# A change to a kernel

A Trainium2 kernel in raw Bass. Each change is traced through the code before it is run; then its result is given, and at the end why.

## The inputs

The reference program's inputs, by name, type and shape:

~~~text
L0_attn_h: float32 [2, 1024, 512]
L0_attn_Wq_c: float32 [512, 128]
L0_attn_Wq_up: float32 [128, 2048]
L0_attn_Wk: float32 [512, 128]
L0_attn_Wv: float32 [512, 128]
L0_attn_W_comp: float32 [8192, 128]
L0_attn_q_norm_w: float32 [128]
L0_attn_k_norm_w: float32 [128]
L0_attn_sink: float32 [16]
L0_attn_Wg: float32 [4, 512, 512]
L0_attn_Wo: float32 [2048, 512]
L0_ffn_wq_gate: int32 [1408, 512]
L0_ffn_s_gate: float32 [1408]
L0_ffn_wq_up: int32 [1408, 512]
L0_ffn_s_up: float32 [1408]
L0_ffn_wq_down: int32 [512, 1408]
L0_ffn_s_down: float32 [512]
L0_c: float32 [2, 512]
L0_wmod: float32 [512, 3072]
~~~

## The kernel

This version passes the check below. Parts that the changes do not touch are left out, as marked.

~~~python
from contextlib import ExitStack
import concourse.bass as bass
from concourse import mybir
F32 = mybir.dt.float32
F32R = mybir.dt.float32r
U32 = mybir.dt.uint32
I32 = mybir.dt.int32
ALU = mybir.AluOpType
ACT = mybir.ActivationFunctionType
AX = mybir.AxisListType
P = 128
BATCH, SEQ, C = 2, 1024, 512
KC = C // P
TILES = BATCH * SEQ // P
# ... lines 15 to 22 left out
GPT = H // HG
GROUPS = TILES * GPT
# ... lines 25 to 27 left out
INTER = 512
HID = 1408
# ... lines 30 to 35 stand in the diff
K_PERSIST = K_SIGN + 2
K_ROPE = K_PERSIST
# ... lines 38 to 41 left out
def since(value):
    return not isinstance(value, int) or value > 0
def token_rows(x, tile):
# ... lines 45 to 51 stand in the diff
        bank = [whole.enter_context(nc.psum_tensor(f"bank{i}", [P, 512], F32)) for i in range(8)]
        x_mid = nc.dram_tensor("x_mid", [TILES * P, C], F32, kind="Internal").ap()
        dram = lambda name, shape: nc.dram_tensor(name, shape, F32, kind="Internal").ap()
        q_parts = dram("q_parts", [TILES, P, 2, P])
# ... lines 56 to 68 stand in the diff
        row = sb(whole, "row", [P, BATCH, C])
        csil = sb(whole, "csil", [P, KC, BATCH])
        with ExitStack() as attn:
            kons = sb(attn, "kons", [P, K_PERSIST])
            low = kons[:, K_LOW:K_LOW + P]
# ... lines 74 to 84 left out
            ga = sb(attn, "ga", [P, BATCH, C])
# ... lines 86 to 88 left out
            with ExitStack() as scope:
                fold_block(nc, scope, sb, bank, Wg, Wo, wmod, Wq_up, table, csil, ident, fold, ga, wup, sumsel, rowsel,
                           s_down, modT2, row, arena)
# ... lines 92 to 109 stand in the diff
        nc.clear_and_free_semaphores(made)
        nc.all_engine_barrier()
    scope.callback(give_back)
    def sem(name):
        made.append(nc.alloc_semaphore(prefix + name))
        return made[-1]
    return sem
def project_block(nc, scope, sb, bank, x_tok, Wq_c, Wk, Wv, W_comp, q_w, k_w, sink, cond, wmod, table,
                  kons, ident, csil, arena, q_parts, k_parts, v_parts, ck_parts, ckT, qw_col, sinkb, sink_r, sink_f, sink_g):
    sem = semaphores(nc, scope)
    KV = 2 * D
    STORES = 2 * 16
    RING = 4
    ccol = sb(scope, "ccol", [P, KC, BATCH])
    mod_w = sb(scope, "mod_w", [P, KC, C])
    modT = sb(scope, "modT", [P, 2 * KC, BATCH])
# ... lines 126 to 129 left out
    xs = arena[:, 0:2 * CHUNK * C].rearrange("p (s t c) -> p s t c", s=2, t=CHUNK)
# ... lines 131 to 135 left out
    hT = sb(scope, "hT", [P, 2, KC, TILES, P], F32R)
# ... lines 137 to 158 left out
    table_in, cond_in, w_in, mod_in, small_in = map(sem, (
# ... lines 160 to 172 left out
    block = scope.enter_context(nc.Block())
# ... lines 174 to 176 left out
    def _(sp):
# ... lines 178 to 229 left out
    def _(act):
# ... lines 231 to 240 left out
        for h in range(HG):
            act.dma_start(sink_r[32 * h:32 * h + 32, :],
                          sink.rearrange("(g h) -> h g", h=HG)[h].partition_broadcast(32),
                          allow_slow_non_contiguous=True).then_inc(small_in, 16)
# ... lines 245 to 255 left out
        def channels(c, b):
            act.wait_ge(hT_mm, c + 1)
            for k in range(KC):
                if c:
                    act.wait_ge(h_lo, KC * (c - 1) + k + 1)
                for out in (hT[:, 0, k, c * CHUNK:(c + 1) * CHUNK].rearrange("p t n -> p (t n)"), hfull[:, k]):
                    act.activation(out, bank[k][:], ACT.Identity, scale=modT[:, KC + k, b:b + 1],
                                   bias=modT[:, k, b:b + 1]).then_inc(h_hi, 1)
        def query_key_value(c, b):
# ... lines 265 to 271 left out
            for t in range(CHUNK):
                act.activation(ksq[:], bank[5 + t // 2][:, (t % 2) * KV:(t % 2) * KV + D], ACT.Square,
                               accum_out=kss[:, t:t + 1]).then_inc(k_sq, 1)
# ... lines 275 to 326 left out
    def _(dve):
# ... lines 328 to 346 left out
        def channels_low(c):
            for k in range(KC):
                dve.wait_ge(h_hi, 2 * (KC * c + k) + 2)
                at = hT[:, :, k, c * CHUNK:(c + 1) * CHUNK].rearrange("p a t n -> p a (t n)")
# ... lines 351 to 417 left out
    def _(pool):
# ... lines 419 to 460 left out
    def _(pe):
        pe.wait_ge(mod_in, 32)
        pe.wait_ge(csil_done, 1)
        for n in range(2 * KC):
            for k in range(KC):
                cols = (shift_w, mod_w[:])[n // KC][:, k, (n % KC) * P:(n % KC + 1) * P]
# ... lines 467 to 470 left out
        def transpose(c):
            pe.wait_ge(z_done, CHUNK * (c + 1))
            if since(c):
                pe.wait_ge(h_hi, 2 * KC * c)
            for k in range(KC):
                for t in range(CHUNK):
                    last = pe.transpose(bank[k][:, t * P:(t + 1) * P], xs[:, c % 2, t, k * P:(k + 1) * P], ident)
            last.then_inc(hT_mm, 1)
# ... lines 479 to 516 left out
        PER = P // M
        def comp(r, first, final):
            for s in range(RING):
                pe.wait_ge(comp_lo, RING * r + (s + 1))
                at = bass.ds((r * RING + s) * PER, PER)
# ... lines 522 to 540 left out
def fold_block(nc, scope, sb, bank, Wg, Wo, wmod, Wq_up, table, csil, ident, fold, ga, wup, sumsel, rowsel,
               s_down, modT2, row, arena):
    sem = semaphores(nc, scope)
# ... lines 544 to 558 left out
    up_in, sel_in, sel_done, up_hi, up_lo, row_step = map(sem, (
        "wup_in", "sel_in", "sel_done", "up_hi", "up_lo", "row_step"))
    block = scope.enter_context(nc.Block())
    wg_rows = Wg.rearrange("g f i -> (g f) i")
    @block.sync
    def _(sp):
        def load_mod(n):
            sp.dma_start(mod_w[n], wmod[:, (2 + n) * C:(3 + n) * C].rearrange("(k p) n -> p k n", p=P)).then_inc(m_in, 16)
        for g in range(G):
            if g:
                sp.wait_ge(o_lo, g)
            sp.dma_start(raw_o[:], Wo[g * INTER:(g + 1) * INTER, :].rearrange("(k p) n -> p k n", p=P)).then_inc(o_in, 16)
            if g:
                sp.wait_ge(gT_mm, g)
            sp.dma_start(raw_g[:], wg_rows[g * HG * D:(g + 1) * HG * D, :].rearrange("(k p) i -> p k i", p=P)
                         ).then_inc(g_in, 16)
            if g == 0:
                sp.dma_start(raw_up[:], Wq_up).then_inc(up_in, 16)
            elif g < 3:
                load_mod(g - 1)
        sp.wait_ge(gT_mm, G)
        load_mod(2)
        sp.wait_ge(o_lo, G)
        load_mod(3)
        sp.wait_ge(up_lo, 1)
        sp.dma_start(sdrow, s_down.partition_broadcast(P)).then_inc(m_in, 16)
        sp.dma_start(selraw, table[:, K_SUMSEL:K_ROWSEL]).then_inc(sel_in, 16)
        sp.wait_ge(sel_done, 1)
        sp.dma_start(selraw, table[:, K_ROWSEL:K_ALL]).then_inc(sel_in, 16)
    @block.tensor
    def _(pe):
        def transpose(g):
            pe.wait_ge(g_in, 16 * (g + 1))
            if g:
                pe.wait_ge(gT_lo, g)
            for i in range(IK):
                for f in range(HG):
                    last = pe.transpose(bank[i][:, f * P:(f + 1) * P], raw_g[:, f, i * P:(i + 1) * P], ident)
            last.then_inc(gT_mm, 1)
# ... lines 598 to 620 left out
        for q in range(2 * KC):
            for k in range(KC):
                cols = mod_w[1 + q // KC][:, k, (q % KC) * P:(q % KC + 1) * P]
# ... lines 624 to 626 left out
    def _(act):
# ... lines 628 to 656 left out
    def _(dve):
        def wg_low(g):
            for i in range(IK):
                dve.wait_ge(gT_hi, IK * g + (i + 1))
                last = dve.tensor_tensor(wgT[:, g % 2, 1, i], bank[i][:], wgT[:, g % 2, 0, i].bitcast(F32), ALU.subtract)
            last.then_inc(gT_lo, 1)
        wg_low(0)
        dve.wait_ge(up_hi, 1)
        dve.tensor_tensor(wup[:, 1], raw_up[:], wup[:, 0].bitcast(F32), ALU.subtract).then_inc(up_lo, 1)
        for g in range(G):
            for f in range(HG):
                if f == HG - 1 and g + 1 < G:
                    wg_low(g + 1)
                dve.wait_ge(f_hi, HG * g + (f + 1))
                dve.tensor_tensor(fold[:, g * HG + f, 1], bank[4 + f][:], fold[:, g * HG + f, 0].bitcast(F32),
                                  ALU.subtract).then_inc(f_lo, 1)
        dve.wait_ge(up_lo, 1)
        dve.wait_ge(mod_mm, 1)
        gate_steps(dve, bank[0:2], sign, mag, ga, mod_step)
        dve.wait_ge(mod_mm, 2)
        gate_steps(dve, bank[2:4], sign, mag, row, row_step)
        dve.wait_ge(m_in, 5 * 16)
        for b in range(BATCH):
            dve.tensor_tensor(row[:, b], row[:, b], sdrow, ALU.mult)
    @block.gpsimd
    def _(pool):
        for g in range(G):
            pool.wait_ge(o_hi, g + 1)
            pool.tensor_tensor(wo[:, g % 2, 1], raw_o[:], wo[:, g % 2, 0].bitcast(F32), ALU.subtract).then_inc(o_lo, 1)
        for n, selector in enumerate((sumsel, rowsel)):
            pool.wait_ge(sel_in, 16 * (n + 1))
            pool.tensor_copy(selector[:].rearrange("p h n -> p (h n)"), selraw).then_inc(sel_done, 1)
def repeat_rows(act, csil, silu_rows, done):
    for b in range(BATCH):
        last = act.activation(silu_rows[:, b], csil[:, :, b:b + 1].broadcast_to([P, KC, P]), ACT.Copy)
    last.then_inc(done, 1)
def gate_steps(dve, bank, sign, mag, gate, step):
    for b in range(BATCH):
        dve.tensor_scalar(sign, bank[b][:], 0.0, 2.0, ALU.is_ge, ALU.mult).then_inc(step, 1)
        dve.tensor_scalar(mag, bank[b][:], -1.0, None, ALU.mult).then_inc(step, 1)
        dve.wait_ge(step, 5 * b + 2)
        dve.tensor_scalar(sign, sign, -1.0, None, ALU.add).then_inc(step, 1)
        dve.scalar_tensor_tensor(mag, bank[b][:], 0.25, mag, ALU.max, ALU.max).then_inc(step, 1)
        dve.wait_ge(step, 5 * b + 4)
        dve.tensor_tensor(gate[:, b], sign, mag, ALU.mult).then_inc(step, 1)
# ... lines 702 to 708 stand in the diff
    rope_st = sb(scope, "rope_st", [P, 2, P])
    k_st = sb(scope, "k_st", [P, 2, 2, 2, P], F32R)
# ... lines 711 to 737 left out
    rec_odd = sb(scope, "rec_odd", [P, P])
    sink_f_odd = sb(scope, "sink_f_odd", [P, GPT])
# ... lines 740 to 746 stand in the diff
    names += [f"{n}{slot}" for n in ("q_in", "rope_in", "k_in", "v_in", "c_in", "x_in", "x_out") for slot in range(2)]
    s = {n: sem("a_" + n) for n in names}
    block = scope.enter_context(nc.Block())
    Q, T, SD, SPV, CC, O, RB, Y = bank
    BODIES = GROUPS // UNROLL
    PROLOGUE = 1
    DEPTH = 5
    class At:
        def __init__(self, m, r, lag):
# ... lines 756 to 758 left out
            self.live = not isinstance(m, int) or 0 <= m * UNROLL + self.c < GROUPS
# ... lines 760 to 762 left out
            return self.m * (UNROLL // GPT) + self.c // GPT
        def tiles(self, back=0):
# ... lines 765 to 771 stand in the diff
                if g.live:
                    operation(g)
# ... lines 774 to 782 stand in the diff
        if since(count):
            engine.wait_ge(s[name], count)
    @block.tensor
    def _(pe):
        def three(out, pairs, start=True, stop=True):
            n = len(pairs)
            for q, (lhs, rhs) in enumerate(pairs):
# ... lines 790 to 793 left out
        def query(g):
            wait(pe, f"q_in{g.tile_slot}", g.loaded())
            wait(pe, "q_sc", g.n(1))
            cols = slice(g.j * WG, (g.j + 1) * WG)
# ... lines 798 to 857 left out
        def compressed_scores(g):
            wait(pe, "q32_out", g.n())
# ... lines 860 to 865 left out
        def transpose_compressed(g):
            wait(pe, "c_nrm", g.n())
            ahead = At(g.m, g.c + 1, 0)
            if ahead.live:
                wait(pe, "q32_out", ahead.n())
            for pair in range(2):
# ... lines 872 to 881 stand in the diff
            wait(act, "exped", g.n())
            wait(act, "pv_mm", g.n(2))
            act.activation(pp[:, g.slot, WHOLE, 0], prob[:, g.slot], ACT.Copy).then_inc(s["p_hi"], 1)
        def squares(g):
            wait(act, "q_mm", g.n())
            wait(act, "q_ms", g.n(2))
            for h in range(HG):
                last = act.activation(sq[:, h], Q[:, h * D:(h + 1) * D], ACT.Square, accum_out=ss[:, g.slot, h:h + 1])
            last.then_inc(s["q_sq"], 1)
        def compressed_high(g):
            wait(act, "cT_mm", g.n())
            wait(act, "cv_mm", g.n(2))
            act.activation(pcT[:, g.slot, 0], T[:, 0:2 * P], ACT.Copy).then_inc(s["cT_hi"], 1)
# ... lines 895 to 898 left out
        def denominator(g):
            wait(act, "sm_mm", g.n())
            wait(act, "rec_st", g.n(1))
            act.activation(den[:], RB[:, 0:P], ACT.Identity, scale=sink_f[:, g.j:g.j + 1],
                           bias=sink_g[:, g.j:g.j + 1]).then_inc(s["den_st"], 1)
# ... lines 904 to 910 left out
        def reciprocal_high(g):
# ... lines 912 to 914 left out
            act.activation(rec_hi[:], rec[:], ACT.Copy, scale=sink_f[:, g.j:g.j + 1]).then_inc(s["r_hi"], 1)
# ... lines 916 to 922 left out
        def query_out(g):
            wait(act, "qT_mm", g.n())
            wait(act, "cc_mm", g.n(1))
            wait(act, "qT_lo", g.n(1))
            act.activation(q32[:], T[:], ACT.Copy, scale=qw_col[:, 0:1]).then_inc(s["q32_out"], 1)
        def query_high(g):
# ... lines 929 to 940 stand in the diff
            wait(dve, "cc_mm", g.n())
            wait(dve, "c_sub", g.n(4))
            mask = kons[:, bass.ds(K_CMASK + (g.tile() % TPB) * NB, NB)].unsqueeze(1).broadcast_to([P, HG, NB])
            dve.scalar_tensor_tensor(logits[:, g.j, :, 0:NB], CC[:, 0:2 * P].rearrange("p (h n) -> p h n", h=HG),
                                     SCALE, mask, ALU.mult, ALU.add).then_inc(s["c_log"], 1)
        def query_low(g):
            wait(dve, "qT_hi", g.n())
            dve.tensor_tensor(qT[:, g.slot, 1], q32[:], qT[:, g.slot, 0].bitcast(F32),
                              ALU.subtract).then_inc(s["qT_lo"], 1)
        def compressed_max(g):
            wait(dve, "c_log", g.n())
            wait(dve, "c_sub", g.n(2))
            dve.tensor_reduce(cmx[:, g.slot], logits[:, g.j], AX.X, ALU.max).then_inc(s["c_max"], 1)
# ... lines 954 to 975 left out
        def merge(g):
# ... lines 977 to 979 left out
            up = kons[:, K_UP:K_UP + P].bitcast(U32).unsqueeze(1).broadcast_to([P, HG, P])
# ... lines 981 to 1000 left out
        def tile_out(g):
            if g.j == GPT - 1:
                wait(dve, "wp_mm", g.n())
                wait(dve, "x_done", g.tile())
                dve.tensor_tensor(y_t[:], Y[:], ga[:, bass.ds(g.tile() // TPB, 1), :].rearrange("p b c -> p (b c)"),
                                  ALU.mult).then_inc(s["y_st"], 1)
        def masked_low(g):
            wait(dve, "p_lo", g.n())
            dve.tensor_tensor(pp[:, g.slot, MASKED, 1].rearrange("p (h n) -> p h n", h=HG),
                              pp[:, g.slot, WHOLE, 1].bitcast(F32).rearrange("p (h n) -> p h n", h=HG),
                              low.unsqueeze(1).broadcast_to([P, HG, P]), ALU.mult).then_inc(s["pm_lo"], 1)
        def divide(g):
# ... lines 1013 to 1015 left out
            dve.tensor_tensor(ao[:], o_sb[:], RB[:], ALU.mult).then_inc(s["ao1"], 1)
# ... lines 1017 to 1026 stand in the diff
            wait(pool, "p_hi", g.n())
            pool.tensor_tensor(pp[:, g.slot, MASKED, 0].rearrange("p (h n) -> p h n", h=HG),
                               pp[:, g.slot, WHOLE, 0].bitcast(F32).rearrange("p (h n) -> p h n", h=HG),
                               low.unsqueeze(1).broadcast_to([P, HG, P]), ALU.mult).then_inc(s["pm_hi"], 1)
        def rsqrt(g):
            wait(pool, "q_ms", g.n())
            pool.tensor_tensor(rq[:, g.slot], rq[:, g.slot], exponent[:], ALU.pow).then_inc(s["q_rs"], 1)
        def compressed_less_max(g):
# ... lines 1035 to 1037 left out
            pool.tensor_tensor(cs[:, g.slot], logits[:, g.j], cmx[:, g.slot].unsqueeze(2).broadcast_to([P, HG, NB + 1]),
                               ALU.subtract).then_inc(s["c_sub"], 1)
        def rotate(g):
            wait(pool, "q_sc", g.n())
            wait(pool, "q_rope", g.n(1))
# ... lines 1043 to 1047 left out
            pool.tensor_tensor(ropb[:, :, HALF:], x[:, :, 0:HALF], over(3 * HALF, HALF), ALU.mult).then_inc(s["q_r1"], 1)
            wait(pool, "q_r1", g.n(1, 3) + 2)
            pool.tensor_tensor(x[:, :, 0:2 * HALF], x[:, :, 0:2 * HALF], over(0, 2 * HALF), ALU.mult).then_inc(s["q_r1"], 1)
            wait(pool, "q_r1", g.n(per=3))
            pool.tensor_tensor(x[:, :, 0:2 * HALF], x[:, :, 0:2 * HALF], ropb[:], ALU.add).then_inc(s["q_rope"], 1)
        def probs_low(g):
            wait(pool, "p_hi", g.n())
            pool.tensor_tensor(pp[:, g.slot, WHOLE, 1], prob[:, g.slot], pp[:, g.slot, WHOLE, 0].bitcast(F32),
                               ALU.subtract).then_inc(s["p_lo"], 1)
        def compressed_over_sum(g):
            wait(pool, "c_rec", g.n())
            wait(pool, "cT_mm", g.n(2))
            pool.tensor_tensor(pc[:, g.slot].rearrange("p (h n) -> p h n", h=HG), cs[:, g.slot, :, 0:NB],
                               crs[:, g.slot].unsqueeze(2).broadcast_to([P, HG, NB]), ALU.mult
                               ).then_inc(s["c_nrm"], 1)
        def add_tile(g):
            if g.j == GPT - 1:
                slot = g.tile_slot
# ... lines 1066 to 1072 stand in the diff
    def _(sp):
        def load(t, slot, nth):
            def free(name, count):
                if since(count):
                    sp.wait_ge(s[name], count)
            free("q_mm", GPT * (t - 1))
            sp.dma_start(q_st[:, slot].bitcast(F32), q_parts[bass.ds(t, 1)].rearrange("t p a n -> (t p) a n")
                         ).then_inc(s[f"q_in{slot}"], 16)
            free("q_rope", GPT * (t - 1))
            sp.dma_start(rope_st[:, slot], table[:, bass.ds(K_ROPE + (t % TPB) * P, P)]).then_inc(s[f"rope_in{slot}"], 16)
# ... lines 1083 to 1086 left out
            sp.dma_start(v_st[:, slot].rearrange("p a b n -> p (a b) n").bitcast(F32),
                         v_parts[bass.ds(t, 1)].rearrange("t p a n -> (t p) a n")).then_inc(s[f"v_in{slot}"], 16)
            free("cv_mm", GPT * (t - 1))
            sp.dma_start(ck_st[:, slot].rearrange("p a b n -> p (a b) n").bitcast(F32),
                         ck_parts[bass.ds(t // TPB, 1)].rearrange("t p a n -> (t p) a n")).then_inc(s[f"c_in{slot}"], 16)
        def store(t, slot, nth):
            sp.wait_ge(s["x_done"], t + 1)
            sp.dma_start(token_rows(x_mid, t), x_t[:, slot]).then_inc(s[f"x_out{slot}"], 16)
# ... lines 1095 to 1100 stand in the diff
                load_x(2, 0)
# ... lines 1102 to 1108 stand in the diff
                load_x(2 * n + (slot - 1), 1 - slot)
                load(t, slot, n)
        for t in range(TILES - 3, TILES):
# ... lines 1112 to 1267 stand in the diff
    scaled = z[:, 0]
    hfull = sb(scope, "hfull2", [P, W])
    stats = sb(scope, "stats2", [P, CHUNK, 6])
    meanvar = sb(scope, "meanvar2", [P, CHUNK, 2])
    rstd = sb(scope, "rstd2", [P, CHUNK])
    minus_half = sb(scope, "minus_half2", [P, CHUNK])
# ... lines 1274 to 1279 stand in the diff
    Y, GU = bank[0:4], bank[4:8]
    AHEAD = HB - KC
    def channel_bank(c, k):
# ... lines 1283 to 1288 stand in the diff
            sp.dma_start(out_tok[(c - 2) * W:(c - 1) * W, :].rearrange("(t p) c -> p t c", p=P), xs[:, slot]
                         ).then_inc(x_out[slot], 16)
            sp.wait_ge(x_out[slot], 16 * (c // 2))
            load_ffn_chunk(sp, x_mid, xs, x_in, c)
        for c in range(CHUNKS - 2, CHUNKS):
            for t in range(CHUNK):
                sp.wait_ge(y2, CHUNK * c + t + 1)
                sp.dma_start(out_tok[(c * CHUNK + t) * P:(c * CHUNK + t + 1) * P, :], xs[:, c % 2, t]
                             ).then_inc(x_out[c % 2], 16)
        for slot in range(2):
# ... lines 1299 to 1311 stand in the diff
            pe.wait_ge(z_done, CHUNK * (c + 1))
            for t in range(CHUNK):
                last = pe.transpose(channel_bank(c, k)[:, t * P:(t + 1) * P], z[:, t, k * P:(k + 1) * P], ident)
            last.then_inc(tr_mm, 1)
        def chunks(passes):
            for k in range(KC):
                transpose(0, k)
            for c in range(CHUNKS):
                for h in range(HB):
                    n = HB * c + h
                    if n >= 2:
                        pe.wait_ge(gued, n - 1)
                    ahead = h >= AHEAD and c + 1 < CHUNKS
                    if ahead:
# ... lines 1326 to 1331 stand in the diff
                        for k in range(KC):
# ... lines 1333 to 1339 stand in the diff
                        down((n - 1) // HB, (n - 1) % HB, passes)
            down(CHUNKS - 1, HB - 1, passes)
        low_parts = pe.value_load(inexact[0:1, 0:1], min_val=0, max_val=P)
# ... lines 1343 to 1347 left out
    def _(act):
        def channels(c, k):
            n, b = KC * c + k, c // (CHUNKS // BATCH)
            act.wait_ge(tr_mm, n + 1)
            if c >= 2:
                act.wait_ge(gu_mm, HB * (c - 1))
            if n:
                act.wait_ge(h_lo, n)
            act.activation(hT[:, c % 2, 0, k], channel_bank(c, k)[:], ACT.Identity, scale=modT[:, KC + k, b:b + 1],
                           bias=modT[:, k, b:b + 1]).then_inc(h_hi, 1)
            act.activation(hfull[:], channel_bank(c, k)[:], ACT.Identity, scale=modT[:, KC + k, b:b + 1],
                           bias=modT[:, k, b:b + 1]).then_inc(h_hi, 1)
        for k in range(KC):
            channels(0, k)
        for c in range(CHUNKS):
            for h in range(HB):
# ... lines 1364 to 1369 left out
                act.activation(gu[:, n % 2], GU[2 * (n % 2)][:], ACT.Silu,
                               scale=sg[:, 0, h:h + 1]).then_inc(silued, 1)
                act.wait_ge(gued, n + 1)
                if n >= 2:
                    act.wait_ge(dn_mm, n - 1)
                act.activation(gus[:, n % 2, 0], gu[:, n % 2], ACT.Copy).then_inc(gu_hi, 1)
# ... lines 1376 to 1381 stand in the diff
            if c:
                dve.wait_ge(rs, 2 * c)
            for t in range(CHUNK):
                dve.bn_stats(stats[:, t], xs[:, slot, t]).then_inc(stat, 1)
# ... lines 1386 to 1388 left out
        def normal(c, tiles):
            dve.wait_ge(rs, 2 * (c + 1))
            if c:
                dve.wait_ge(tr_mm, KC * c)
            for t in tiles:
                dve.tensor_scalar(z[:, t], xs[:, c % 2, t], meanvar[:, t, 0:1], rstd[:, t:t + 1],
                                  ALU.subtract, ALU.mult).then_inc(z_done, 1)
# ... lines 1396 to 1399 left out
        def tiles_out(c):
            dve.wait_ge(dn_mm, HB * (c + 1))
            if c + 1 < CHUNKS:
                dve.wait_ge(tr_mm, KC * (c + 2))
            for t in range(CHUNK):
# ... lines 1405 to 1407 left out
                dve.tensor_tensor(scaled, Y[t][:], row[:, c // (CHUNKS // BATCH)], ALU.mult).then_inc(y1, 1)
                dve.wait_ge(y1, n + 1)
# ... lines 1410 to 1426 stand in the diff
                    if h == 3:
                        statistics(c + 1)
# ... lines 1429 to 1431 left out
    @block.gpsimd
    def _(pool):
        pool.wait_ge(init, 1)
        for c in range(CHUNKS):
            for h in range(HB):
                n = HB * c + h
                if (c, h) == (0, 0) or (h == 3 and c + 1 < CHUNKS):
                    k = c if h == 0 else c + 1
                    pool.wait_ge(var, CHUNK * (k + 1))
                    if k:
                        pool.wait_ge(z_done, CHUNK * k)
                    pool.tensor_scalar(rstd[:], meanvar[:, :, 1], 1.0, LN_EPS, ALU.mult, ALU.add).then_inc(rs, 1)
                    pool.wait_ge(rs, 2 * k + 1)
                    pool.tensor_tensor(rstd[:], rstd[:], minus_half[:], ALU.pow).then_inc(rs, 1)
                pool.wait_ge(gu_hi, n + 1)
                if n >= 2:
                    pool.wait_ge(dn_mm, n - 1)
                pool.tensor_tensor(gus[:, n % 2, 1], gu[:, n % 2], gus[:, n % 2, 0].bitcast(F32),
                                   ALU.subtract).then_inc(gu_lo, 1)
def _table(np):
    t = np.zeros((P, K_ALL), np.float32)
    p = np.arange(P)
    i = (p % (P // M)) * M + p // (P // M)
    t[:, K_IDENT:K_IDENT + P] = np.eye(P)
    t[:, K_LOW:K_LOW + P] = i[:, None] <= i[None, :]
    t[:, K_UP:K_UP + P] = i[:, None] > i[None, :]
    inv = np.float32(1.0) / np.float32(10000.0) ** (np.arange(0, 2 * HALF, 2, dtype=np.float32) / np.float32(2 * HALF))
    ang = np.arange(SEQ, dtype=np.float32)[:, None] * inv[None, :].astype(np.float32)
    cos, sin = np.cos(ang), np.sin(ang)
    rope = np.concatenate([cos, cos, -sin, sin], axis=1).reshape(TPB, P, P)[:, i]
    t[:, K_ROPE:K_IDENT] = rope.transpose(1, 0, 2).reshape(P, TPB * P)
    pos, end = np.arange(SEQ), np.arange(NB) * M + M - 1
    mask = np.where(end[None, :] < pos[:, None], 0.0, -1e30).reshape(TPB, P, NB)[:, i]
    t[:, K_CMASK:K_SIGN] = mask.transpose(1, 0, 2).reshape(P, TPB * NB)
    t[:, K_SIGN], t[:, K_SIGN + 1] = 1 - 2 * (p % 2), p % 2
    for h in range(HG):
        t[:, K_SUMSEL + h * P + 32 * h:K_SUMSEL + h * P + 32 * h + 32] = 1.0
# ... lines 1469 to 1484 stand in the diff
    build_program(nc, *args, out)
    r = run_bass_kernel_spmd(nc, [arrays], core_ids=[0])
    return r.results[0]["out"]
~~~

## The check

Each version is built for the chip and then run in the instruction-level simulator with its race detector on. The run must end, and the outputs must be finite and agree with the reference within bounds. A version can fail by a data race, a semaphore race, a deadlock, NaN or inf, wrong values, a read of memory that it has not written, or a refusal by the build. The simulator fills memory that was never written with NaN and refuses most reads of bytes that still belong to an earlier tile.

## Change 1, to the kernel above

~~~diff
--- before.py
+++ after.py
@@ -30,6 +30,11 @@
 HB = HID // P
 EARLY = 5
 ZERO_POINT = 128.0
+WB = 3 * C
+PIECES = 8
+PIECE = HB * WB // PIECES
+CUTS = 4
+EXACT_SQUARES = 4096.0 ** 2
 LN_EPS, RMS_EPS = 1e-5, 1e-6
 K_LOW, K_UP, K_CMASK = 0, P, 2 * P
 K_SIGN = K_CMASK + TPB * NB
@@ -45,7 +50,7 @@
     rows = x[bass.ds(tile * P, P), :] if not isinstance(tile, int) else x[tile * P:(tile + 1) * P, :]
     return rows.rearrange("(n m) c -> m n c", m=M)
 def build_program(nc, x_in, Wq_c, Wq_up, Wk, Wv, W_comp, q_w, k_w, sink, Wg, Wo,
-                  wq_gate, s_gate, wq_up, s_up, wq_down, s_down, cond, wmod, table, out):
+                  wq_blocks, s_blocks, s_down, cond, wmod, table, out):
     with ExitStack() as whole:
         def sb(scope, name, shape, dt=F32):
             return scope.enter_context(nc.sbuf_tensor(name, shape, dt))
@@ -56,13 +61,15 @@
         k_parts = dram("k_parts", [BATCH * (TPB + 1), P, 2, P])
         v_parts = dram("v_parts", [TILES, P, 4, P])
         ck_parts = dram("ck_parts", [BATCH, P, 4, P])
+        wq_words = dram("wq_words", [P, HB * WB])
         x_tok = x_in.rearrange("b t c -> (b t) c")
         out_tok = out.rearrange("b t c -> (b t) c")
         identity = sb(whole, "identity", [P, P])
         ident = identity[:]
         arena = sb(whole, "arena", [P, 2 * EARLY * C])
-        raw_early = arena[:].bitcast(I32).rearrange("p (w h c) -> p w h c", w=2, h=EARLY)
-        gate_in, up_in = (whole.enter_context(nc.semaphore(n)) for n in ("gate_in", "up_in"))
+        words_out = whole.enter_context(nc.semaphore("words_out"))
+        inexact = sb(whole, "inexact", [P, 1], I32)
+        sg = sb(whole, "sg", [P, 2, HB])
         xs_ffn = arena[:, 0:2 * CHUNK * C].rearrange("p (s t c) -> p s t c", s=2, t=CHUNK)
         xs_in = [whole.enter_context(nc.semaphore(f"xs_in{slot}")) for slot in range(2)]
         modT2 = sb(whole, "modT2", [P, 2 * KC, BATCH])
@@ -92,18 +99,10 @@
             with ExitStack() as scope:
                 attend_block(nc, scope, sb, bank, x_tok, x_mid, q_parts, k_parts, v_parts, ck_parts, table,
                              kons, ident, low, ckT, wup, fold, sumsel, rowsel, qw_col, sinkb, sink_f, sink_g, ga,
-                             wq_gate, wq_up, raw_early, gate_in, up_in)
+                             wq_blocks, wq_words, words_out, s_blocks, sg, arena, inexact, xs_ffn, xs_in)
         with ExitStack() as scope:
-            wT = sb(scope, "wT", [P, HB, 2, 2, KC, P], F32R)
-            wd = sb(scope, "wd", [P, HB, 2, C], F32R)
-            sg = sb(scope, "sg", [P, 2, HB])
-            inexact = sb(scope, "inexact", [P, 1], I32)
-            with ExitStack() as first:
-                ffn_prepare(nc, first, sb, bank, wq_gate, wq_up, s_gate, s_up, wq_down, ident, raw_early, gate_in, up_in,
-                            wT, wd, sg, inexact, x_mid, xs_ffn, xs_in)
-            with ExitStack() as second:
-                ffn_block(nc, second, sb, bank, x_mid, out_tok, ident, arena, xs_ffn, xs_in, wT, wd, sg, row, modT2,
-                          inexact)
+            ffn_block(nc, scope, sb, bank, x_mid, out_tok, ident, arena, xs_ffn, xs_in, wq_words, words_out, sg, row,
+                      modT2, inexact)
 def semaphores(nc, scope, prefix=""):
     made = []
     def give_back():
@@ -702,7 +701,7 @@
         dve.wait_ge(step, 5 * b + 5)
 def attend_block(nc, scope, sb, bank, x_tok, x_mid, q_parts, k_parts, v_parts, ck_parts, table, kons, ident, low,
                  ckT, wup, fold, sumsel, rowsel, qw_col, sinkb, sink_f, sink_g, ga,
-                 wq_gate, wq_up, raw_early, gate_in, up_in):
+                 wq_blocks, wq_words, words_out, s_blocks, sg, arena, inexact, xs_ffn, xs_in):
     sem = semaphores(nc, scope)
     WG = HG * P
     q_st = sb(scope, "q_st", [P, 2, 2, P], F32R)
@@ -740,7 +739,12 @@
     rden = sb(scope, "rden", [P, 2, P], F32R)
     x_t = sb(scope, "x_t", [P, 2, C])
     y_t = sb(scope, "y_t", [P, C])
-    names = ("consts q_mm q_sq q_ms q_rs q_sc q_r1 q_rope qT_mm q32_out qT_hi qT_lo "
+    squares_w = sb(scope, "squares_w", [P, PIECES * CUTS])
+    flag = sb(scope, "flag", [P, 2])
+    ones = sb(scope, "ones", [P, P])
+    minus_zero = sb(scope, "minus_zero", [P, 1])
+    words = arena[:, 2 * EARLY * C - PIECE:]
+    names = ("words_in small_in w_squared flagged flag_mm consts q_mm q_sq q_ms q_rs q_sc q_r1 q_rope qT_mm q32_out qT_hi qT_lo "
              "sc_mm cc_mm merged tanhed exped p_hi p_lo pm_hi pm_lo "
              "c_log c_max c_sub c_exp c_sum c_rec c_nrm cT_mm cT_hi cT_lo "
              "pv_mm o_out sm_mm den_st den_full rec_st r_hi r_lo rb_mm cv_mm ao1 ao2 ao_hi ao_lo wp_mm y_st x_done").split()
@@ -765,7 +769,7 @@
             return self.tile() + (1 - back)
         def loaded(self):
             return (self.m + self.c // UNROLL) * 16 + 16
-    def steps(engine, *operations):
+    def steps(engine, *operations, body_end=None):
         def step(m, r):
             for lag, operation in operations:
                 g = At(m, r, lag)
@@ -774,9 +778,13 @@
         for m in range(PROLOGUE):
             for r in range(UNROLL):
                 step(m, r)
+            if body_end:
+                body_end(m)
         with engine.Fori(PROLOGUE, BODIES) as m:
             for r in range(UNROLL):
                 step(m, r)
+            if body_end:
+                body_end(m)
         for r in range(DEPTH):
             step(BODIES, r)
     def wait(engine, name, count):
@@ -872,10 +880,13 @@
                 cols = slice(pair * P, (pair + 1) * P)
                 last = pe.transpose(T[:, cols], pc[:, g.slot, cols], ident)
             last.then_inc(s["cT_mm"], 1)
-        wait(pe, "consts", 3)
+        wait(pe, "consts", 5)
         steps(pe, (0, query), (3, denominators), (1, compressed_scores), (2, transpose_compressed),
               (3, compressed_values), (2, sums), (1, window_scores), (2, window_values), (4, project),
               (0, transpose_query))
+        wait(pe, "flagged", 3)
+        wait(pe, "q_sc", GROUPS)
+        pe.matmul(Q[:, 0:1], ones[:], flag[:, 1:2], start=True, stop=True).then_inc(s["flag_mm"], 1)
     @block.scalar
     def _(act):
         def probs_high(g):
@@ -929,12 +940,16 @@
             wait(act, "q32_out", g.n())
             wait(act, "sc_mm", g.n(2))
             act.activation(qT[:, g.slot, 0], q32[:], ACT.Copy).then_inc(s["qT_hi"], 1)
-        wait(act, "consts", 3)
-        for w, (weights, arrived) in enumerate(((wq_gate, gate_in), (wq_up, up_in))):
-            act.dma_start(raw_early[:, w], weights[0:EARLY * P, :].rearrange("(h p) c -> p h c", p=P)).then_inc(arrived, 16)
+        def weight_squares(m):
+            wait(act, "words_in", 16 * m + 16)
+            for n in range(CUTS):
+                piece = words[:, n * (PIECE // CUTS):(n + 1) * (PIECE // CUTS)]
+                act.activation(piece, piece.bitcast(I32), ACT.Square, bias=minus_zero[:, 0:1],
+                               accum_out=squares_w[:, bass.ds(m * CUTS + n, 1)]).then_inc(s["w_squared"], 1)
+        wait(act, "consts", 5)
         steps(act, (1, query_out), (0, squares), (1, query_high), (2, compressed_high), (2, denominator),
               (1, compressed_exp), (3, out_high), (1, tanh), (1, exp), (1, probs_high), (2, window_out),
-              (2, reciprocal_high))
+              (2, reciprocal_high), body_end=weight_squares)
     @block.vector
     def _(dve):
         def compressed_logits(g):
@@ -1017,10 +1032,20 @@
         dve.memset(exponent[:], -0.5).then_inc(s["consts"], 1)
         dve.tensor_copy(logits[:].rearrange("p g h n -> p (g h) n")[:, :, NB], sinkb[:]).then_inc(s["consts"], 1)
         dve.tensor_scalar(sink_f_odd[:], sink_f[:], kons[:, K_SIGN + 1:K_SIGN + 2], None, ALU.mult).then_inc(s["consts"], 1)
-        wait(dve, "consts", 3)
+        dve.memset(minus_zero[:], -ZERO_POINT).then_inc(s["consts"], 1)
+        dve.memset(ones[:], 1.0).then_inc(s["consts"], 1)
+        wait(dve, "consts", 5)
         steps(dve, (3, reciprocal_low), (2, masked_low), (3, divide), (0, mean_square), (1, compressed_logits),
               (1, query_low), (1, compressed_max), (3, add_compressed), (2, compressed_low), (0, scale_query),
               (1, merge), (1, compressed_sum), (2, reciprocal), (3, out_low), (4, tile_out))
+        wait(dve, "w_squared", PIECES * CUTS)
+        dve.tensor_reduce(flag[:, 0:1], squares_w[:], AX.X, ALU.max).then_inc(s["flagged"], 1)
+        wait(dve, "flagged", 1)
+        dve.tensor_scalar(flag[:, 0:1], flag[:, 0:1], EXACT_SQUARES, None, ALU.is_lt).then_inc(s["flagged"], 1)
+        wait(dve, "flagged", 2)
+        dve.tensor_scalar(flag[:, 1:2], flag[:, 0:1], -1.0, 1.0, ALU.mult, ALU.add).then_inc(s["flagged"], 1)
+        wait(dve, "flag_mm", 1)
+        dve.tensor_copy(inexact[:], Q[:, 0:1])
     @block.gpsimd
     def _(pool):
         def masked_high(g):
@@ -1066,7 +1091,7 @@
                 wait(pool, "y_st", g.tiles())
                 wait(pool, f"x_in{slot}", g.loaded())
                 pool.tensor_tensor(x_t[:, slot], x_t[:, slot], y_t[:], ALU.add).then_inc(s["x_done"], 1)
-        wait(pool, "consts", 3)
+        wait(pool, "consts", 5)
         steps(pool, (2, compressed_over_sum), (2, masked_high), (0, rsqrt), (5, add_tile), (1, compressed_less_max), (0, rotate),
               (1, probs_low))
     @block.sync
@@ -1095,6 +1120,12 @@
             sp.wait_ge(s[f"x_out{slot}"], 16 * nth + 16)
         def load_x(t, slot):
             sp.dma_start(x_t[:, slot], token_rows(x_tok, t)).then_inc(s[f"x_in{slot}"], 16)
+        def load_words(m):
+            if since(m):
+                sp.wait_ge(s["w_squared"], CUTS * m)
+            sp.dma_start(words.bitcast(I32), wq_blocks[:, bass.ds(m * PIECE, PIECE)]).then_inc(s["words_in"], 16)
+            sp.dma_start(wq_words[:, bass.ds(m * PIECE, PIECE)].bitcast(I32), wq_blocks[:, bass.ds(m * PIECE, PIECE)]
+                         ).then_inc(words_out, 16)
         for t in range(4):
             if t == 3:
                 store(0, 0, 0)
@@ -1102,7 +1133,12 @@
             load(t, t % 2, t // 2)
             if t < 2:
                 load_x(t, t)
+            if t == 1:
+                load_words(0)
+                sp.dma_start(sg[:], s_blocks).then_inc(s["small_in"], 16)
+        load_words(1)
         with sp.Fori(2, TILES // 2) as n:
+            load_words(n)
             for slot in range(2):
                 t = 2 * n + slot
                 store(2 * n + (slot - 3), 1 - slot, n + (slot - 3) // 2)
@@ -1112,156 +1148,17 @@
             store(t, t % 2, t // 2)
             if t == TILES - 3:
                 load_x(TILES - 1, (TILES - 1) % 2)
-def ffn_prepare(nc, scope, sb, bank, wq_gate, wq_up, s_gate, s_up, wq_down, ident, raw_early, gate_in, up_in,
-                wT, wd, sg, inexact, x_mid, xs, x_in):
-    sem = semaphores(nc, scope, "f_")
-    raw_late = sb(scope, "raw_late", [P, 2, HB - EARLY, C], I32)
-    raw_down = sb(scope, "raw_down", [P, 2, HID], I32)
-    conv = sb(scope, "conv", [P, 2, 2, C])
-    conv_down = raw_down[:].bitcast(F32)
-    junk = sb(scope, "junk", [P, 2 * C])
-    junk_d = conv[:, 0, 0]
-    ones = sb(scope, "ones", [P, P])
-    square = sb(scope, "square", [P, HB + 3 * KC])
-    flag = sb(scope, "flag", [P, 2])
-    down_in = [sem("down_in0"), sem("down_in1")]
-    gate_late, up_late = sem("gate_late"), sem("up_late")
-    small_in, conved, tr_mm, w_hi, w_lo, squared, flagged, flag_mm = map(sem, (
-        "small_in", "conved", "tr_mm", "w_hi", "w_lo", "squared", "flagged", "flag_mm"))
-    block = scope.enter_context(nc.Block())
-    THIRDS = [(lo, min(lo + 4, HB)) for lo in range(0, HB, 4)]
-    def blocks(engine, body):
-        for h in range(3):
-            body(h, h % 2)
-        with engine.Fori(1, EARLY // 2) as i:
-            body(2 * i + 1, 1)
-            body(2 * i + 2, 0)
-        with engine.Fori(EARLY // 2, HB // 2) as i:
-            body(2 * i + 1, 1, True)
-            body(2 * i + 2, 0, True)
-    @block.sync
-    def _(sp):
-        for w, (weights, arrived) in enumerate(((wq_gate, gate_late), (wq_up, up_late))):
-            sp.dma_start(raw_late[:, w], weights[EARLY * P:, :].rearrange("(h p) c -> p h c", p=P)).then_inc(arrived, 16)
-        for o in range(2):
-            sp.dma_start(raw_down[:, o], wq_down[o * P:(o + 1) * P, :]).then_inc(down_in[o], 16)
-        sp.dma_start(sg[:, 0], s_gate.rearrange("(h p) -> p h", p=P), allow_slow_non_contiguous=True).then_inc(small_in, 16)
-        sp.dma_start(sg[:, 1], s_up.rearrange("(h p) -> p h", p=P), allow_slow_non_contiguous=True).then_inc(small_in, 16)
-        sp.wait_ge(conved, 2 * EARLY)
-        for c in range(2):
-            load_ffn_chunk(sp, x_mid, xs, x_in, c)
-        for o in range(2, KC):
-            sp.wait_ge(tr_mm, 2 * HB + 3 * (o - 1))
-            sp.dma_start(raw_down[:, o % 2], wq_down[o * P:(o + 1) * P, :]).then_inc(down_in[o % 2], 16)
-        sp.wait_ge(small_in, 32)
-    @block.vector
-    def _(dve):
-        def convert(h, parity, late):
-            for w, arrived in enumerate((gate_late, up_late) if late else (gate_in, up_in)):
-                dve.wait_ge(arrived, 16)
-                raw, at = (raw_late, h - EARLY) if late else (raw_early, h)
-                if not isinstance(h, int) or h >= 2:
-                    dve.wait_ge(tr_mm, 2 * h + (w - 3))
-                dve.tensor_scalar(conv[:, parity, w:w + 1], raw[:, w, bass.ds(at, 1)], -ZERO_POINT, None,
-                                  ALU.add).then_inc(conved, 1)
-        def low(h, parity):
-            for w in range(2):
-                dve.wait_ge(w_hi, 2 * h + (w + 1))
-                out = wT[:, bass.ds(h, 1), w].rearrange("p a s k n -> p (a s) k n")
-                dve.tensor_tensor(out[:, 1], bank[2 * parity + w][:].rearrange("p (k n) -> p k n", k=KC),
-                                  out[:, 0].bitcast(F32), ALU.subtract).then_inc(w_lo, 1)
-        def convert_and_low(h, parity, late=False):
-            convert(h, parity, late)
-            if since(h):
-                low(h - 1, 1 - parity)
-        dve.memset(ones[:], 1.0).then_inc(flagged, 1)
-        blocks(dve, convert_and_low)
-        low(HB - 1, 0)
-        def convert_down(o):
-            dve.wait_ge(down_in[o % 2], 16 * (o // 2) + 16)
-            dve.tensor_scalar(conv_down[:, o % 2], raw_down[:, o % 2], -ZERO_POINT, None, ALU.add).then_inc(conved, 1)
-        convert_down(0)
-        for o in range(KC):
-            if o + 1 < KC:
-                convert_down(o + 1)
-            for n, (lo, hi) in enumerate(THIRDS):
-                q = 3 * o + n
-                dve.wait_ge(w_hi, 2 * HB + q + 1)
-                dve.tensor_tensor(wd[:, lo:hi, 1, o * P:(o + 1) * P],
-                                  bank[4 + q % 4][:, 0:(hi - lo) * P].rearrange("p (h n) -> p h n", n=P),
-                                  wd[:, lo:hi, 0, o * P:(o + 1) * P].bitcast(F32), ALU.subtract).then_inc(w_lo, 1)
-        dve.wait_ge(squared, HB + 3 * KC)
-        dve.tensor_reduce(flag[:, 0:1], square[:], AX.X, ALU.max).then_inc(flagged, 1)
-        dve.wait_ge(flagged, 2)
-        dve.tensor_scalar(flag[:, 1:2], flag[:, 0:1], 0.0, None, ALU.is_gt).then_inc(flagged, 1)
-        dve.wait_ge(flag_mm, 1)
-        dve.tensor_copy(inexact[:], bank[0][:, 0:1])
-    @block.scalar
-    def _(act):
-        def high(h, parity):
-            for w in range(2):
-                act.wait_ge(tr_mm, 2 * h + (w + 1))
-                act.activation(wT[:, bass.ds(h, 1), w, 0].rearrange("p a k n -> p (a k) n"),
-                               bank[2 * parity + w][:].rearrange("p (k n) -> p k n", k=KC), ACT.Copy).then_inc(w_hi, 1)
-        def squares(h):
-            act.wait_ge(w_lo, 2 * h + 2)
-            if since(h):
-                act.wait_ge(squared, h)
-            act.activation(junk[:].rearrange("p (w k n) -> p w k n", w=2, k=KC),
-                           wT[:, bass.ds(h, 1), :, 1].rearrange("p a w k n -> p (a w) k n").bitcast(F32),
-                           ACT.Square, accum_out=square[:, bass.ds(h, 1)]).then_inc(squared, 1)
-        def high_and_squares(h, parity, late=False):
-            high(h, parity)
-            if since(h):
-                squares(h - 1)
-        blocks(act, high_and_squares)
-        squares(HB - 1)
-        def down_high(q, o, lo, hi):
-            act.wait_ge(tr_mm, 2 * HB + q + 1)
-            act.activation(wd[:, lo:hi, 0, o * P:(o + 1) * P],
-                           bank[4 + q % 4][:, 0:(hi - lo) * P].rearrange("p (h n) -> p h n", n=P),
-                           ACT.Copy).then_inc(w_hi, 1)
-        def down_squares(q, o, lo, hi):
-            act.wait_ge(w_lo, 2 * HB + q + 1)
-            act.wait_ge(squared, HB + q)
-            act.activation(junk_d[:, 0:(hi - lo) * P].rearrange("p (h n) -> p h n", n=P),
-                           wd[:, lo:hi, 1, o * P:(o + 1) * P].bitcast(F32), ACT.Square,
-                           accum_out=square[:, HB + q:HB + q + 1]).then_inc(squared, 1)
-        pieces = [(3 * o + n, o, lo, hi) for o in range(KC) for n, (lo, hi) in enumerate(THIRDS)]
-        for piece in pieces:
-            down_high(*piece)
-            if piece[0]:
-                down_squares(*pieces[piece[0] - 1])
-        down_squares(*pieces[-1])
-    @block.tensor
-    def _(pe):
-        def transpose(h, parity, late=False):
-            for w in range(2):
-                pe.wait_ge(conved, 2 * h + (w + 1))
-                if not isinstance(h, int) or h >= 2:
-                    pe.wait_ge(w_lo, 2 * h + (w - 3))
-                for k in range(KC):
-                    last = pe.transpose(bank[2 * parity + w][:, k * P:(k + 1) * P],
-                                        conv[:, parity, w, k * P:(k + 1) * P], ident)
-                last.then_inc(tr_mm, 1)
-        blocks(pe, transpose)
-        for o in range(KC):
-            pe.wait_ge(conved, 2 * HB + o + 1)
-            for n, (lo, hi) in enumerate(THIRDS):
-                q = 3 * o + n
-                if q >= 4:
-                    pe.wait_ge(w_lo, 2 * HB + q - 3)
-                for h in range(lo, hi):
-                    last = pe.transpose(bank[4 + q % 4][:, (h - lo) * P:(h - lo + 1) * P],
-                                        conv_down[:, o % 2, h * P:(h + 1) * P], ident)
-                last.then_inc(tr_mm, 1)
-        pe.wait_ge(flagged, 3)
-        pe.wait_ge(w_lo, 2 * HB)
-        pe.matmul(bank[0][:, 0:1], ones[:], flag[:, 1:2], start=True, stop=True).then_inc(flag_mm, 1)
+        load_ffn_chunk(sp, x_mid, xs_ffn, xs_in, 0)
+        sp.wait_ge(s["w_squared"], PIECES * CUTS)
+        load_ffn_chunk(sp, x_mid, xs_ffn, xs_in, 1)
+        sp.wait_ge(s["small_in"], 16)
 def load_ffn_chunk(sp, x_mid, xs, x_in, c):
     sp.dma_start(xs[:, c % 2], x_mid[c * W:(c + 1) * W, :].rearrange("(t p) c -> p t c", p=P)).then_inc(x_in[c % 2], 16)
-def ffn_block(nc, scope, sb, bank, x_mid, out_tok, ident, arena, xs, x_in, wT, wd, sg, row, modT, inexact):
+def ffn_block(nc, scope, sb, bank, x_mid, out_tok, ident, arena, xs, x_in, wq_words, words_out, sg, row, modT, inexact):
     sem = semaphores(nc, scope, "g_")
+    w_hi = sb(scope, "w_hi", [P, HB, WB], F32R)
+    w_lo = sb(scope, "w_lo", [P, HB, WB], F32R)
+    parts = (w_hi, w_lo)
     XS = 2 * CHUNK * C
     gu = arena[:, XS:XS + 2 * W].rearrange("p (s w) -> p s w", s=2)
     z = sb(scope, "z2", [P, CHUNK, C])
@@ -1274,6 +1171,7 @@
     hT = sb(scope, "hT2", [P, 2, 2, KC, W], F32R)
     gus = sb(scope, "gus", [P, 2, 2, W], F32R)
     x_out = [sem("x_out0"), sem("x_out1")]
+    w_in, hi_done, lo_done = sem("w_in"), sem("hi_done"), sem("lo_done")
     init, stat, var, rs, z_done, tr_mm, h_hi, h_lo, gu_mm, silued, gued, gu_hi, gu_lo, dn_mm, y1, y2 = map(sem, (
         "init stat var rs z_done tr_mm h_hi h_lo gu_mm silued gued gu_hi gu_lo dn_mm y1 y2".split()))
     block = scope.enter_context(nc.Block())
@@ -1283,6 +1181,9 @@
         return GU[k] if c == 0 else GU[2 * ((HB * (c - 1) + AHEAD + k) % 2)]
     @block.sync
     def _(sp):
+        sp.wait_ge(words_out, 16 * PIECES)
+        for h in range(HB):
+            sp.dma_start(w_lo[:, h].bitcast(F32), wq_words[:, h * WB:(h + 1) * WB]).then_inc(w_in, 16)
         for c in range(2, CHUNKS):
             slot = c % 2
             sp.wait_ge(y2, CHUNK * (c - 1))
@@ -1299,13 +1200,20 @@
             sp.wait_ge(x_out[slot], 16 * (CHUNKS // 2 - 1 + CHUNK))
     @block.tensor
     def _(pe):
+        def weights(h, passes):
+            pe.wait_ge(hi_done, h + 1)
+            if len(passes) == 3:
+                pe.wait_ge(lo_done, h + 1)
         def down(c, h, passes):
             pe.wait_ge(gu_lo, HB * c + h + 1)
+            if c == 0:
+                weights(h, passes)
             for t in range(CHUNK):
                 if h == 0 and c:
                     pe.wait_ge(y1, CHUNK * (c - 1) + t + 1)
                 for n, (w, x) in enumerate(passes):
-                    last = pe.matmul(Y[t][:], gus[:, (HB * c + h) % 2, x, t * P:(t + 1) * P], wd[:, h, w],
+                    last = pe.matmul(Y[t][:], gus[:, (HB * c + h) % 2, x, t * P:(t + 1) * P],
+                                     parts[w][:, h, 2 * C:3 * C],
                                      start=(h == 0 and n == 0), stop=(h == HB - 1 and n == len(passes) - 1))
             last.then_inc(dn_mm, 1)
         def transpose(c, k):
@@ -1326,6 +1234,8 @@
                         transpose(c + 1, h - AHEAD)
                     if n == 0:
                         pe.wait_ge(h_hi, 2 * 2)
+                    if c == 0:
+                        weights(h, passes)
                     for w in (1, 0):
                         if w == 0 and ahead:
                             pe.wait_ge(h_hi, 2 * (KC * (c + 1) + h - AHEAD) + 2)
@@ -1333,7 +1243,8 @@
                             if h == 0 and w == 1:
                                 pe.wait_ge(h_lo, KC * c + k + 1)
                             for q, (a, x) in enumerate(passes):
-                                last = pe.matmul(GU[2 * (n % 2) + w][:], wT[:, h, w, a, k], hT[:, c % 2, x, k],
+                                cols = slice(w * C + k * P, w * C + (k + 1) * P)
+                                last = pe.matmul(GU[2 * (n % 2) + w][:], parts[a][:, h, cols], hT[:, c % 2, x, k],
                                                  start=(k == 0 and q == 0), stop=(k == KC - 1 and q == len(passes) - 1))
                     last.then_inc(gu_mm, 1)
                     if n:
@@ -1376,6 +1287,13 @@
     @block.vector
     def _(dve):
         dve.memset(minus_half[:], -0.5).then_inc(init, 1)
+        def weight_high(h):
+            dve.wait_ge(w_in, 16 * (h + 1))
+            dve.tensor_scalar(w_hi[:, h], w_lo[:, h].bitcast(I32), -ZERO_POINT, None, ALU.add).then_inc(hi_done, 1)
+        def weight_low(h):
+            dve.wait_ge(hi_done, h + 1)
+            dve.scalar_tensor_tensor(w_lo[:, h], w_lo[:, h].bitcast(I32), -ZERO_POINT, w_hi[:, h].bitcast(F32),
+                                     ALU.add, ALU.subtract).then_inc(lo_done, 1)
         def statistics(c):
             slot = c % 2
             dve.wait_ge(x_in[slot], 16 * (c // 2 + 1))
@@ -1410,17 +1328,23 @@
                 dve.tensor_tensor(xs[:, c % 2, t], xs[:, c % 2, t], scaled, ALU.add).then_inc(y2, 1)
         statistics(0)
         normal(0, range(CHUNK))
+        weight_high(0)
         for k in range(KC):
             channels_low(0, k)
+        weight_high(1)
         for c in range(CHUNKS):
             for h in range(HB):
                 n = HB * c + h
                 if h >= AHEAD and c + 1 < CHUNKS:
                     channels_low(c + 1, h - AHEAD)
+                if c == 0 and h + 2 < HB:
+                    weight_high(h + 2)
                 dve.wait_ge(silued, n + 1)
                 dve.scalar_tensor_tensor(gu[:, n % 2], GU[2 * (n % 2) + 1][:], sg[:, 1, h:h + 1],
                                          gu[:, n % 2],
                                          ALU.mult, ALU.mult).then_inc(gued, 1)
+                if c == 0:
+                    weight_low(h)
                 if h == 0 and c:
                     tiles_out(c - 1)
                 if c + 1 < CHUNKS:
@@ -1469,16 +1393,25 @@
         t[32 * h:32 * h + 2, K_ROWSEL + h * P:K_ROWSEL + (h + 1) * P] = 1.0
     return t
 _INS = ["L0_attn_h", "L0_attn_Wq_c", "L0_attn_Wq_up", "L0_attn_Wk", "L0_attn_Wv", "L0_attn_W_comp",
-        "L0_attn_q_norm_w", "L0_attn_k_norm_w", "L0_attn_sink", "L0_attn_Wg", "L0_attn_Wo",
-        "L0_ffn_wq_gate", "L0_ffn_s_gate", "L0_ffn_wq_up", "L0_ffn_s_up", "L0_ffn_wq_down", "L0_ffn_s_down",
-        "L0_c", "L0_wmod"]
+        "L0_attn_q_norm_w", "L0_attn_k_norm_w", "L0_attn_sink", "L0_attn_Wg", "L0_attn_Wo"]
+_LAST = ["L0_ffn_s_down", "L0_c", "L0_wmod"]
+def _layouts(np, inputs):
+    def contraction_first(w):
+        return w.reshape(HB, P, KC, P).transpose(3, 0, 2, 1).reshape(P, HB, C)
+    gate, up = (contraction_first(inputs[n]) for n in ("L0_ffn_wq_gate", "L0_ffn_wq_up"))
+    down = inputs["L0_ffn_wq_down"].reshape(C, HB, P).transpose(2, 1, 0)
+    blocks = np.concatenate([gate, up, down], axis=2).reshape(P, HB * WB)
+    scales = np.stack([inputs[n].reshape(HB, P).T for n in ("L0_ffn_s_gate", "L0_ffn_s_up")], axis=1)
+    return [("wq_blocks", np.ascontiguousarray(blocks)), ("s_blocks", np.ascontiguousarray(scales))]
 def kernel(**inputs):
     import numpy as np
     import concourse.bacc as bacc
     from concourse.bass_utils import run_bass_kernel_spmd
     nc = bacc.Bacc("TRN2", target_bir_lowering=False, num_devices=1)
     arrays, args = {}, []
-    for name, a in [(n, np.ascontiguousarray(inputs[n])) for n in _INS] + [("table", _table(np))]:
+    inputs = {n: np.asarray(a) for n, a in inputs.items()}
+    plain = lambda names: [(n, np.ascontiguousarray(inputs[n])) for n in names]
+    for name, a in plain(_INS) + _layouts(np, inputs) + plain(_LAST) + [("table", _table(np))]:
         arrays[f"in_{name}"] = a
         args.append(nc.dram_tensor(f"in_{name}", a.shape, mybir.dt.from_np(a.dtype), kind="ExternalInput").ap())
     out = nc.dram_tensor("out", (BATCH, SEQ, C), F32, kind="ExternalOutput").ap()
~~~

### Trace

1. Hunks in diff order.
 - Constants: WB=1536, HB=11, PIECES=8, PIECE=11·1536/8=2112, CUTS=4, EXACT_SQUARES=2^24.
 - build_program: DRAM `wq_words`; `words_out`, `inexact` and `sg` move to the whole scope; `ffn_prepare` is gone.
 - attend_block buffers: `squares_w`, `flag`, `ones`, `minus_zero`, and `words` in the arena; semaphores `words_in small_in w_squared flagged flag_mm`; `body_end`.
 - Tensor: `consts` 5, and a last matmul into Q. Scalar: `weight_squares`. Vector: two memsets and the flag chain. Pool: `consts` 5. Sync: `load_words`, the `sg` load, chunk loads.
 - ffn_block: `w_hi`, `w_lo`, `w_in`, `hi_done`, `lo_done`; eleven weight loads; `weights`, `weight_high`, `weight_low`; new operand slices.
 - Host: `_layouts` and the argument lists.

2. Arena bytes. The arena has 2·5·512=5120 words per partition, and `words` is columns 3008 to 5119. A 512-column bank holds CHUNK·P columns, so CHUNK=4: xs slot 0 is 0 to 2047 and slot 1 is 2048 to 4095. Can a chunk load overwrite a piece still being squared? Chunk 0 does not overlap it. Chunk 1 does, and follows `sp.wait_ge(s["w_squared"], PIECES * CUTS)`, 32 increments, one per cut. Closed.

3. Piece pipeline. Piece 0 is issued with no wait; ScalarE waits for `words_in` 16 and adds 4 to `w_squared`. `load_words(1)` waits for 4, the middle trip n=4 for 16, the last n=7 for 28. Each load of a piece is issued only after the previous piece has been consumed, so `words_in` never has two DMAs in flight. The squares write their own cut in place, and `squares_w` column 4m+n is written once for each of 32 columns. `words_out` does have several DMAs in flight, but its only wait is for all 128, the full total.

4. Can the sync queue deadlock with ScalarE? There are 8 bodies of two tiles. `load_words(n)` waits for the squares at the end of body n-1, which needs tiles up to 2n-1 and piece n-1. Tiles 2n-2 and 2n-1 are loaded in trip n-1, after piece n-1. For n=2, tiles 0 to 3 and piece 1 precede the loop. The x load of tile 2n-1 and the store of tile 2n-3 come later in trip n; the add that needs that x has lag 5 from the tile's last group, so it belongs to a later body. At t=3 the `store(0, 0, 0)` needs ScalarE past body 0, hence piece 0, which was issued at t=1. No cycle.

5. Constants. VectorE now makes five increments: exponent, logits, sink_f_odd, minus_zero, ones. All four compute engines wait for 5. `minus_zero` and `ones` are therefore written before ScalarE and TensorE read them.

6. Flag chain. `flagged` goes 1, 2, 3, with a wait between each dependent pair. TensorE waits for 3 and for `q_sc` at GROUPS, the same reader count that `query` uses before overwriting Q, then writes Q[:,0:1]. VectorE copies it after `flag_mm`. With stored weights 0 to 255 a cut sums to at most 528·16384=8,650,752, below 2^24=16,777,216, so the flag is 0 and `inexact` is 0. `value_load` runs in the next block.

7. Space in ffn_block. The two new weight tensors take 2·11·1536·4=135168 bytes per partition. The old wT took 11·2·2·4·128·4=90112 and wd 11·2·512·4=45056, together 135168. No growth there. The `sg` load is covered by the wait for `small_in` 16; its host layout is [P, 2, HB], as read by `sg[:, 1, h:h + 1]`.

8. Layout. `contraction_first` puts column k·128+p of block h at w·C+k·P, which is what `cols` takes. The down part is [p, h, c], taken by `2 * C:3 * C`. Values agree.

9. Weight order in ffn_block. Is a three-pass run stuck? TensorE would wait for `lo_done` h+1 before the matmuls of h, while `weight_low(h)` stands behind `dve.wait_ge(silued, n + 1)`, which needs those matmuls. For h=0 that is a cycle. It needs the three-pass branch; the branch lines are left out, but a zero `inexact` should select the shorter list. So it is latent for data in 0 to 255.

10. Two-pass run. `weight_high(0)` and `weight_high(1)` precede the loop, and h+2 is made in trip h before the `silued` wait. TensorE at h=2 needs `hi_done` 3, made in trip 0; at h=10 it needs 11, made in trip 8. `weight_low(h)` writes only w_lo, which two passes do not read. No cycle, no conflict.

11. Arrival of the weights. Sync issues, with no wait in between:
 `sp.dma_start(w_lo[:, h].bitcast(F32), wq_words[:, h * WB:(h + 1) * WB]).then_inc(w_in, 16)` for h=0..10, all on one semaphore. VectorE runs `dve.wait_ge(w_in, 16 * (h + 1))`. Is 16 proof that load 0 landed? Each load spreads over 16 DMA engines, each adding 1 as its own share lands. With load 1 in flight, load 0 may have contributed 15 and load 1's faster engine 1, giving 16. The Trainium skill's page "DMA: Bandwidth & Descriptors" states exactly this for DMAs sharing a semaphore, and that completion is not first-in first-out per issuing engine. Does any other line order them? `sp.wait_ge(words_out, 16 * PIECES)` orders only the copies into `wq_words`. Nothing closes this: the waits for 16 up to 160 can be met by increments of different loads. Only the wait for 176 is a total.

12. Contrast with the neighbours: `x_in` and `x_out` are split by slot; `o_in` and `g_in` have a consumer wait between issues; `small_in` and `words_out` are waited for at their total. The intermediate waits on `w_in` have none of these protections.

13. Weighing. The attend pipeline, arena reuse, flag and layouts hold. The three-pass deadlock depends on a branch that this data should not take. The unordered increments on `w_in` exist on every run, starting at `weight_high(0)`, whose read of `w_lo[:, 0]` is also left unprotected. The wait is the first thing at fault, so a semaphore race is forecast; the remaining doubt is whether loads on one queue are treated as ordered.

Verdict before the run: it fails with a semaphore race (chance of passing: 22 in 100).

### Result

The version failed with a semaphore race.

~~~text
SemaphoreRace: DVE (I-8902) waits for semaphore $105 g_w_in >= 16, which can be met by SP (I-5372) (incremented it to 16) and also by SP (I-5382) (incremented it to 176): on hardware the wait may pass after either.
~~~

## Trying a fix

Step 11 found this fault: DVE's wait for g_w_in >= 16 is `weight_high(0)`'s, SP I-5372 raises the count to 16, and I-5382, which takes it to 176, matches the eleventh load. Each intermediate wait needs its own load's increments, so each block gets its own semaphore.

~~~diff
--- before.py
+++ after.py
@@ -1172,5 +1172,6 @@
     gus = sb(scope, "gus", [P, 2, 2, W], F32R)
     x_out = [sem("x_out0"), sem("x_out1")]
-    w_in, hi_done, lo_done = sem("w_in"), sem("hi_done"), sem("lo_done")
+    w_in = [sem(f"w_in{h}") for h in range(HB)]
+    hi_done, lo_done = sem("hi_done"), sem("lo_done")
     init, stat, var, rs, z_done, tr_mm, h_hi, h_lo, gu_mm, silued, gued, gu_hi, gu_lo, dn_mm, y1, y2 = map(sem, (
         "init stat var rs z_done tr_mm h_hi h_lo gu_mm silued gued gu_hi gu_lo dn_mm y1 y2".split()))
@@ -1184,5 +1185,5 @@
         sp.wait_ge(words_out, 16 * PIECES)
         for h in range(HB):
-            sp.dma_start(w_lo[:, h].bitcast(F32), wq_words[:, h * WB:(h + 1) * WB]).then_inc(w_in, 16)
+            sp.dma_start(w_lo[:, h].bitcast(F32), wq_words[:, h * WB:(h + 1) * WB]).then_inc(w_in[h], 16)
         for c in range(2, CHUNKS):
             slot = c % 2
@@ -1289,5 +1290,5 @@
         dve.memset(minus_half[:], -0.5).then_inc(init, 1)
         def weight_high(h):
-            dve.wait_ge(w_in, 16 * (h + 1))
+            dve.wait_ge(w_in[h], 16)
             dve.tensor_scalar(w_hi[:, h], w_lo[:, h].bitcast(I32), -ZERO_POINT, None, ALU.add).then_inc(hi_done, 1)
         def weight_low(h):
~~~

Each `w_in[h]` receives one increment of 16 from one load, and `weight_high` waits for all of it, for h from 0 to 10. No other load can meet that wait. The patch takes ten more semaphores; the message's $105 suggests room below 256. No wait is added, so no new cycle arises. The three-pass cycle of step 9 remains, but step 6 gives `inexact` 0. A fault hidden behind the first is the main doubt. Chance of passing: 86 in 100.

The patched version passed the check.

The pass confirms that `w_in[h]` at 16 is accepted for the loads of all eleven blocks; the patched version was not run on a chip. The patch cures the fault: each wait counts its own load in full. The loads still go out with no wait between them, so no overlap is given up; the price is ten semaphores. The three-pass cycle of step 9, `lo_done` against `silued`, is another place to mend and was not tested by this run.

## Why change 1 failed

The rule is that a partial count on a semaphore shared by DMAs in flight does not prove that a given one of them has landed. It comes from the Trainium skill's "DMA: Bandwidth & Descriptors". Before the change, `gate_late` and `up_late` took one load each, and each `down_in[o % 2]` was reused only after a wait on `tr_mm`.

On a chip the result could be wrong: that page reports stale partitions observed on trn2 in one test program with this pattern. Here `weight_high` could convert stale bytes into `w_hi`. Not run on a chip.

The trace in hindsight. The forecast of a semaphore race was right, and step 11 decided it. The run settles the doubt left in step 13: the increments of these loads, all on one queue and one semaphore, are not taken as ordered.

Step 1 says that `words_out` moves to the whole scope; it is new there, which changes nothing in the verdict. Step 4 relied on `GPT` and `UNROLL`, whose values are left out. Step 6 assumed weights of 0 to 255. Steps 9 and 10 relied on left-out pass lists and branch lines. The three-pass cycle of step 9 is untouched by the repair and so also stands in the patched version; whether it hangs was not tested.

To carry over. When a change issues several DMAs with no wait between them, check whether any consumer waits for less than the total on a semaphore they share; if so, the increments that the wait does not count must be ordered after that wait or after the increments that it counts, and sharing one queue does not order them. Otherwise give each load in flight its own semaphore, or wait for the total.
